# A change to a kernel

A Trainium2 kernel in Tile. Each change is traced through the code before it is run; then its result is given, and at the end why.

## The inputs

From the reference program:

~~~python
kernel_name = 'mk_flamingo_gated_d4_seqx_r8_c030b7'
~~~

The reference program's inputs, by name, type and shape:

~~~text
x: float32 [4, 256, 256]
ctx_512: float32 [4, 256, 64]
g_xattn: float32 [4]
g_ffn: float32 [4]
L0_xattn_W_k: float32 [64, 64]
L0_xattn_b_k: float32 [64]
L0_xattn_ln_gamma: float32 [256]
L0_xattn_ln_beta: float32 [256]
L0_ffn_gate_w: float32 [256, 8]
L0_ffn_gate_b: float32 [8]
L0_ffn_expert_w: float32 [8, 256, 256]
L0_ffn_expert_b: float32 [8, 256]
L1_xattn_Wq: float32 [256, 256]
L1_xattn_Wkv_expand: float32 [512, 64]
L1_xattn_Wout: float32 [256, 256]
L1_ffn_w_gate: float32 [1024, 256]
L1_ffn_w_up: float32 [1024, 256]
L1_ffn_w_down: float32 [256, 1024]
L2_xattn_Wq: float32 [64, 64]
L2_xattn_Wk: float32 [64, 64]
L2_xattn_gamma_raw: float32 []
L2_ffn_w12: float32 [8, 256, 256]
L2_ffn_w3: float32 [8, 256, 128]
L2_ffn_router_w: float32 [8, 256]
L2_ffn_expert_bias: float32 [8]
L2_ffn_sw1: float32 [1024, 256]
L2_ffn_sw2: float32 [1024, 256]
L2_ffn_sw3: float32 [256, 1024]
L3_ffn_W_router: float32 [8, 256]
L3_ffn_W_sgate: float32 [1, 256]
L3_ffn_Ws_gate_up: float32 [256, 1408]
L3_ffn_Ws_down: float32 [704, 256]
L3_ffn_We_gate_up: float32 [8, 256, 352]
L3_ffn_We_down: float32 [8, 176, 256]
~~~

## The kernel

This version passes the check below. Parts that the changes do not touch are left out, as marked.

~~~python
from contextlib import ExitStack, contextmanager
import numpy as np
import concourse.bass as bass
import concourse.tile as tile
from concourse import mybir
from concourse._compat import with_exitstack
from concourse.masks import make_identity
F32 = mybir.dt.float32
BF16 = mybir.dt.bfloat16
U32 = mybir.dt.uint32
AF = mybir.ActivationFunctionType
ALU = mybir.AluOpType
# ... lines 13 to 15 left out
P = 128
B, S, D, C = 4, 256, 256, 64
NT = B * S // P
HT = NT // 2
TH = HT * P
KC = D // P
E = 8
# ... lines 23 to 30 left out
ROUND = 12582912.0
# ... lines 32 to 39 left out
CHUNKS2S = [P] * (SH2 // P)
CHUNKS3S = [min(P, SH3 - c) for c in range(0, SH3, P)]
NB = (2 * B * S + E * (P - 1)) // P
@with_exitstack
def flamingo(ctx: ExitStack, tc: tile.TileContext, a: dict, out: bass.AP):
    nc = tc.nc
    const = ctx.enter_context(tc.tile_pool(name="const", bufs=1))
    wpool = ctx.enter_context(tc.tile_pool(name="wpool", bufs=10))
    xtp = ctx.enter_context(tc.tile_pool(name="xtp", bufs=2))
    xnp = ctx.enter_context(tc.tile_pool(name="xnp", bufs=10))
# ... lines 50 to 53 left out
    def psum(stage, singles, doubles):
        with ExitStack() as both:
            for n, bufs in ((1, singles), (2, doubles)):
                if bufs:
                    pools[n] = both.enter_context(
                        tc.tile_pool(name=f"ps{n}_{stage}", bufs=bufs, space=PSUM, reuse_waits="tile")
                    )
            yield
    def bank(dtype=F32):
        return pools[1].tile([P, 512 if dtype == F32 else 1024], dtype, tag="b1", name="b1")
# ... lines 64 to 67 left out
    def sm(shape, name, dtype=F32):
        return small.tile([P, *shape], dtype, tag=name, name=name)
# ... lines 70 to 85 left out
    kv1 = until_l1.enter_context(tc.tile_pool(name="kv1", bufs=1))
# ... lines 87 to 101 left out
    rows = const.tile([P, 2, D], F32, tag="rows", name="rows")
    nc.sync.dma_start(rows[:, 0, :], a["ln_gamma"].partition_broadcast(P))
    nc.sync.dma_start(rows[:, 1, :], a["ln_beta"].partition_broadcast(P))
    gates = const.tile([P, 2, 4], F32, tag="gates", name="gates")
    nc.sync.dma_start(gates[:, 0, :], a["g_xattn"].partition_broadcast(P))
    nc.sync.dma_start(gates[:, 1, :], a["g_ffn"].partition_broadcast(P))
    gam = const.tile([P, 1], F32, tag="gam", name="gam")
    nc.sync.dma_start(gam, a["gamma_raw"].partition_broadcast(P))
    nc.sync.dma_start(cw[:, CW_K1:], a["cw"][:, CW_K1:])
    router = const.tile([P, KC, 3 * E + 1], F32, tag="router", name="router")
    nc.sync.dma_start(router, a["router"])
    rbias = const.tile([P, 2, E], F32, tag="rbias", name="rbias")
    nc.sync.dma_start(rbias[:, 0, :], a["gate_b"].partition_broadcast(P))
    nc.sync.dma_start(rbias[:, 1, :], a["expert_bias"].partition_broadcast(P))
    ebias = const.tile([16, P], F32, tag="ebias", name="ebias")
    nc.sync.dma_start(ebias, a["expert_b"].rearrange("(p f) -> p f", p=16))
    raw = [[weights(a["l1_w0"][j], FF1) for j in range(2)]]
    ws0 = [weights(a["expert_w"][j], KC * 2 * D) for j in range(E // 2)]
    had = const.tile([P, P], F32, tag="had", name="had")
    nc.sync.dma_start(had, a["hadamard"])
    ident = const.tile([P, P], F32, tag="ident", name="ident")
    make_identity(nc, ident)
    ones = const.tile([P, P], F32, tag="ones", name="ones")
    nc.gpsimd.memset(ones, 1.0)
    iota = const.tile([P, E], F32, tag="iota", name="iota")
    nc.gpsimd.iota(iota, [[1, E]], base=0, channel_multiplier=0, allow_small_or_imprecise_dtypes=True)
    neghalf = const.tile([P, HT], F32, tag="neghalf", name="neghalf")
# ... lines 129 to 145 left out
    def normalized(h, mv, rstd, shift):
        tiles = []
        for i in range(HT):
            xn = xnp.tile([P, D], F32, tag="xn", name="xn")
            nc.scalar.activation(
                xn, x[h * HT + i], AF.Identity, bias=shift[:, i : i + 1], scale=rstd[:, i : i + 1]
            )
            tiles.append(xn)
        return tiles
    def layernorm(h):
# ... lines 156 to 164 left out
        tiles = []
        for i in range(HT):
            xn = xnp.tile([P, D], F32, tag="xn", name="xn")
            nc.vector.tensor_scalar(
                xn, x[h * HT + i], mv[:, i, 0:1], rstd[:, i : i + 1], ALU.subtract, ALU.mult
            )
            tiles.append(xn)
        return tiles
    def transposed(tiles):
        xt = xtp.tile([P, KC, TH], F32, tag="xnT", name="xnT")
        for kc in range(KC):
            pt = bank()
            for i, xn in enumerate(tiles):
                nc.tensor.transpose(pt[:, i * P : (i + 1) * P], xn[:, kc * P : (kc + 1) * P], ident)
            evac(xt[:, kc, :], pt)
        return xt
    def project(dst, lhs, rhs):
        for kc in range(KC):
            nc.tensor.matmul(dst, lhs(kc), rhs(kc), start=kc == 0, stop=kc == KC - 1)
    def route(xt, c0, n):
        pl = bank()[:, : HT * n].rearrange("p (t e) -> p t e", e=n)
        for i in range(HT):
            project(
                pl[:, i, :], lambda kc: xt[:, kc, i * P : (i + 1) * P], lambda kc: router[:, kc, c0 : c0 + n]
            )
        return pl
    def in_order(engine=mybir.EngineType.PE):
        return tc.manual_schedule(engines={engine})
    def top2(vals, hot):
        m8 = sm([HT, E], "top_m8")
        i8 = sm([HT, E], "top_i8", U32)
        for i in range(HT):
            nc.vector.max(out=m8[:, i, :], in_=vals[:, i, :])
            nc.vector.max_index(out=i8[:, i, :], in_max=m8[:, i, :], in_values=vals[:, i, :])
        at = sm([HT, 2], "top_at")
        nc.vector.tensor_copy(at, i8[:, :, 0:2])
        io = iota.unsqueeze(1).to_broadcast([P, HT, E])
# ... lines 202 to 208 stand in the diff
            nc.vector.tensor_add(mask[:, :NT, :], hot[:, 0], hot[:, 1])
            pr = bank()[:, : (NT + 1) * E].rearrange("p (t e) -> p t e", e=E)
            for t in (NT, *range(NT)):
                r = (t + 1) % (NT + 1)
                nc.tensor.matmul(
                    pr[:, r:, :], onesb, mask[:, t : t + 1, :].to_broadcast([P, NT + 1 - r, E]),
                    start=t == NT, stop=False, skip_group_check=True,
                )
            nc.tensor.matmul(pr, before, mask, start=False, stop=True, skip_group_check=True)
            nb = self.sm([E], "d_nb")
            nc.vector.tensor_scalar(nb, pr[:, NT, :], 1.0 / P, 0.5 - 0.5 / P, ALU.mult, ALU.add)
            nc.vector.tensor_scalar_add(nb, nb, ROUND)
            nc.vector.tensor_scalar(nb, nb, ROUND, None, ALU.subtract)
            before_e = self.sm([E, E], "d_before")
            nc.vector.tensor_mul(before_e, lower, nb.unsqueeze(1).to_broadcast([P, E, E]))
            first = self.sm([E], "d_first")
            nc.vector.tensor_reduce(first, before_e, AX.X, ALU.add)
            end = self.sm([E], "d_end")
            nc.vector.tensor_add(end, first, nb)
            nc.vector.tensor_scalar_mul(first, first, float(P))
            place = self.sm([NT, E], "d_place")
            nc.vector.tensor_tensor(place, pr[:, :NT, :], first.unsqueeze(1).to_broadcast([P, NT, E]), ALU.add)
            pick = self.sm([2, NT, E], "d_pick")
# ... lines 232 to 239 stand in the diff
                ALU.is_ge,
            )
            of = self.sm([NB], "d_expert")
# ... lines 243 to 249 stand in the diff
        def sm(self, shape, name, dtype=F32):
# ... lines 251 to 275 stand in the diff
                xbT = self.pool.tile([P, KC, P], F32, tag="d_xT", name="d_xT", bufs=3)
                evac(xbT.rearrange("p k t -> p (k t)"), pt)
                state[n] = w, xbT
            def up(n):
                w, xbT = state[n]
                pg = bank()[:, : 2 * ff]
                project(pg, lambda kc: xbT[:, kc, :], lambda kc: w[:, kc * 2 * ff : (kc + 1) * 2 * ff])
                hb = self.pool.tile([P, ff], F32, tag="d_h", name="d_h", bufs=3)
                nc.scalar.activation(hb, pg[:, :ff], AF.Silu)
                nc.vector.tensor_mul(hb, hb, pg[:, ff:])
                state[n] = w, hb
            def turn_round(n):
                w, hb = state[n]
                pt = bank()[:, : parts * P]
                for c in range(parts):
                    nc.tensor.transpose(pt[:hs, c * P : (c + 1) * P], hb[:, c * hs : (c + 1) * hs], ident)
                hbT = self.pool.tile([P, parts * P], F32, tag="d_hT", name="d_hT", bufs=3)
                evac(hbT[:hs], pt[:hs])
                state[n] = w, hbT
            def down(n):
                w, hbT = state.pop(n)
                po = bank()[:, :D]
                for c in range(parts):
                    c0 = KC * 2 * ff + c * D
                    nc.tensor.matmul(
                        po, hbT[:hs, c * P : (c + 1) * P], w[:hs, c0 : c0 + D], start=c == 0, stop=c == parts - 1
# ... lines 302 to 323 stand in the diff
            project(
                pg[side][:hs],
                lambda kc: w[:, (side * KC + kc) * hs : (side * KC + kc + 1) * hs],
# ... lines 327 to 333 stand in the diff
    class Sparse:
        def __init__(self, hid, name, sizes, router, scale, ff, parts):
            self.hid, self.name, self.router, self.scale = hid, name, router, scale
            self.ff, self.parts = ff, parts
# ... lines 338 to 347 stand in the diff
            half = slice(h * HT, (h + 1) * HT)
            self.router(h, xt, self.hot[:, :, half], self.combine[:, half])
        def shared(self, h, xt):
            ws = self.ws
            hT = self.hid.tile([P, SH2 // P, TH], F32, tag="hT", name="hT")
            for j, (w, hs) in enumerate(ws):
                swiglu(hT[:hs, j, :], w, hs, xt)
                yield
            for i in range(HT):
                po = bank()[:, :D]
                for j, (w, hs) in enumerate(ws):
                    nc.tensor.matmul(
                        po, hT[:hs, j, i * P : (i + 1) * P], w[:hs, 4 * hs : 4 * hs + D],
                        start=j == 0, stop=j == len(ws) - 1,
                    )
                add_scaled(h * HT + i, po, self.scale(h, i))
                yield
        def work(self, h, n):
# ... lines 366 to 373 stand in the diff
    graph = const.tile([P, NT, S], F32, tag="graph", name="graph")
    gsim = kv1.tile([P, NT, S], F32, tag="gsim", name="gsim")
    def graph_projections(qkT2):
        for side, c0 in enumerate((CW_Q2, CW_K2)):
            pk = bank()
            for i in range(2):
                nc.tensor.matmul(
# ... lines 381 to 384 left out
    def graph_scores(h, qkT2):
        ps = [bank().rearrange("p (i s) -> p i s", i=2) for _ in range(2)]
# ... lines 387 to 395 left out
    def graph_rounds():
        for t in range(NT):
            left = gsim[:, t, :]
            for k in range(0, TOPK2, 8):
                m8 = sm([8], "g_m8")
                nc.vector.max(out=m8, in_=left)
                if k + 8 < TOPK2:
                    work = kv1.tile([P, S], F32, tag="g_work", name="g_work", bufs=3)
                    nc.vector.match_replace(out=work, in_to_replace=m8, in_values=left, imm_value=LOWEST)
                    left = work
                    yield
            last = (TOPK2 - 1) % 8
            nc.vector.scalar_tensor_tensor(
                graph[:, t, :], gsim[:, t, :], m8[:, last : last + 1], graph[:, t, :], ALU.is_ge, ALU.mult
            )
            yield
    rounds = graph_rounds()
    def graph_rows(n):
        for _ in range(n):
            next(rounds, None)
    def graph_batch(b):
        pt = bank()
# ... lines 418 to 428 left out
    def keys1(j):
        pk = [bank() for _ in range(2)]
# ... lines 431 to 436 left out
        for i in range(2):
            src = pk[i].rearrange("p (h s) -> p h s", h=2)
            if i:
                nc.vector.tensor_scalar(dst[:, :, i, :], src, bk[:, C : C + 1], None, ALU.add)
            else:
                nc.scalar.activation(dst[:, :, i, :], src, AF.Identity, bias=bk[:, C : C + 1])
    def values1(h, it):
        pk = [bank()[:, : H1 * D1] for _ in range(2)]
# ... lines 445 to 454 left out
    wsums = [sm([2], "w_sum") for _ in range(3)]
# ... lines 456 to 461 left out
    def ternary_mean(n):
        pw = bank()[:, :2]
        nc.tensor.matmul(pw, ones, wsums[n], start=True, stop=True)
        m, r = mw[:, n : n + 1], rmw[:, n : n + 1]
        nc.vector.tensor_reduce(m, pw, AX.X, ALU.add)
        nc.vector.tensor_scalar(m, m, 1.0 / (FF1 * D), 1e-5, ALU.mult, ALU.max)
        nc.vector.reciprocal(r, m)
# ... lines 469 to 477 left out
    def choose(pl):
        lg = sm([HT, E], "r_lg")
        nc.vector.tensor_add(lg, pl, rbias[:, 0:1, :].to_broadcast([P, HT, E]))
        hot = sm([2, HT, E], "top_hot")
# ... lines 482 to 490 left out
    with tc.tile_pool(name="l0a", bufs=1) as lp:
# ... lines 492 to 530 left out
        def similarities(h, oT):
            sims = [[bank().rearrange("p (i s) -> p i s", i=2) for _ in range(2)] for _ in range(2)]
# ... lines 533 to 548 left out
        def factors(square):
            ve = sm([HT], "s0_ve")
            nc.vector.tensor_scalar(ve, square, 1.0 / (S * 256.0), 1e-6, ALU.mult, ALU.add)
# ... lines 552 to 554 left out
        def softmax0(pss, rstd, between=lambda: None):
# ... lines 556 to 559 left out
            for i in range(HT):
                nc.vector.scalar_tensor_tensor(
                    sim[:, i, :], pss[i // 2][:, i % 2, :], rstd[:, i : i + 1], rows[:, 1, :], ALU.mult, ALU.add
                )
                if i % 2:
# ... lines 565 to 567 left out
                    for k in (i - 1, i):
                        nc.scalar.activation(
                            sim[:, k, :], sim[:, k, :], AF.Exp, bias=nmax[:, k : k + 1], accum_out=ssum[:, k : k + 1]
# ... lines 571 to 574 left out
        def add0(h, sim, ssum):
            rec = sm([HT], "s0_rec")
            nc.vector.reciprocal(rec, ssum)
            nc.vector.tensor_scalar_mul(rec, rec, gate(0, 0))
            for i in range(HT):
                add_scaled(h * HT + i, sim[:, i, :], rec[:, i : i + 1])
        stats1 = statistics(1)
        eb_parts = tc.dram_tile([3, E * D], BF16, name="eb_parts")
        for n in range(3):
            eb_n = const.tile([16, P], BF16, tag=f"eb_{n}", name=f"eb_{n}")
# ... lines 585 to 588 left out
        eb = const.tile([P, 2 * D], BF16, tag="eb", name="eb")
# ... lines 590 to 599 left out
        weighted = softmax0(pss, rstd, lambda: oT.append(out_of(1, xt)))
# ... lines 601 to 609 left out
        pl = route(xt0, 0, E)
        weighted = softmax0(pss, rstd)
        counts0 = choose(pl)
        add0(1, *weighted)
    l1a = until_l1.enter_context(tc.tile_pool(name="l1a", bufs=2))
    identb = const.tile([P, P], BF16, tag="identb", name="identb")
    nc.vector.tensor_copy(identb, ident)
    onesb = const.tile([P, P], BF16, tag="onesb", name="onesb")
    nc.gpsimd.memset(onesb, 1.0)
    cmask = const.tile([P, 3, P], BF16, tag="cmask", name="cmask")
    nc.gpsimd.memset(cmask, 0.0)
    for blk in (0, 2):
        nc.gpsimd.affine_select(
# ... lines 623 to 632 stand in the diff
    )
    lower = const.tile([P, E, E], F32, tag="lower", name="lower")
    nc.gpsimd.memset(lower, 1.0)
    nc.gpsimd.affine_select(
        out=lower, in_=lower, pattern=[[1, E], [-1, E]], compare_op=ALU.is_ge, fill=0.0, base=-1,
        channel_multiplier=0,
    )
    block = const.tile([P, NB], F32, tag="block", name="block")
    nc.gpsimd.iota(block, [[1, NB]], base=0, channel_multiplier=0, allow_small_or_imprecise_dtypes=True)
    part = const.tile([P, 1], F32, tag="part", name="part")
    nc.gpsimd.iota(part, [[1, 1]], base=0, channel_multiplier=1, allow_small_or_imprecise_dtypes=True)
    in_l0f = until_l1.enter_context(ExitStack())
    l0f = in_l0f.enter_context(tc.tile_pool(name="l0f", bufs=2))
    def dense(i, xt, counts):
        pes = [bank() for _ in range(E // 2)]
        for j, pe in enumerate(pes):
            nc.tensor.matmul(
                pe, onesb[32 * j : 32 * j + 3, :], eb[32 * j : 32 * j + 3, :], start=True, stop=False
            )
        means = []
        for j, pe in enumerate(pes):
            for kc in range(KC):
                nc.tensor.matmul(
                    pe, xt[:, kc, i * P : (i + 1) * P], ws0[j][:, kc * 2 * D : (kc + 1) * 2 * D],
                    start=False, stop=kc == KC - 1,
                )
            if j % 2 == 0:
                re = l0f.tile([P, 4, D], F32, tag="re", name="re", bufs=3)
                means.append(re)
            for e in (2 * j, 2 * j + 1):
                nc.scalar.activation(
                    re[:, e % 4, :], pe[:, (e % 2) * D : (e % 2 + 1) * D], AF.Relu, scale=counts[:, i, e : e + 1]
# ... lines 665 to 672 left out
    def add_mean(t):
        add_scaled(t, means.pop(t), gate(1, 0))
    stats1 = statistics(1)
    shared_copies[0] = False
    wq = weights(a["l1_wq"], KC * 4 * P)
    raw += [[weights(a[f"l1_w{n}"][j], FF1) for j in range(2)] for n in (1, 2)]
    means = {}
    def ffn_tile(t, rounds, early=lambda: None):
        parts = dense(t % HT, *((xt0, counts0) if t < HT else (xt1, counts1)))
# ... lines 682 to 687 left out
        means[t] = sum_up(parts)
# ... lines 689 to 695 left out
    nc.scalar.activation(
        graph.rearrange("p t s -> p (t s)"), gsim.rearrange("p t s -> p (t s)"), AF.Sigmoid, scale=1.0 / 16.0
    )
    nc.scalar.activation(gam, gam, AF.Sigmoid)
# ... lines 700 to 703 left out
    pl = route(xt1, 0, E)
    part_of_keys(1)
    chosen = []
    def choose_and_clip():
        chosen.append(choose(pl))
# ... lines 709 to 716 left out
    stats1 = []
    ffn_tile(4, 2)
    ternary_mean(1)
    ternary_scale(1)
    ffn_tile(5, 5, lambda: ternary_clip(1))
    tiles1 = normalized(0, *stats1)
    ternary_round(1)
# ... lines 724 to 732 stand in the diff
            return slice(32 * n, 32 * (n + 1))
        def masked():
            pn = [bank() for _ in range(4)]
            for n in range(4):
                nc.tensor.matmul(
                    pn[n][:, : 3 * P].rearrange("p (a k) -> p a k", a=3)[:, 0::2, :], identb,
                    cmask[:, 0::2, :], start=True, stop=False,
                )
            return pn
        class Maxima:
            def __init__(self, b, xt):
                self.b = b
                tok = slice((b % 2) * S, (b % 2 + 1) * S)
                self.qT = lp.tile([P, 4, S], F32, tag="qT1", name="qT1", bufs=3)
                for j in range(4):
                    pq = bank()[:, :S]
                    project(
                        pq, lambda kc: wq[:, kc * 512 + j * P : kc * 512 + (j + 1) * P],
                        lambda kc: xt[:, kc, tok],
                    )
                    evac(self.qT[:, j, :], pq)
            def score(self, j):
                b, qT = self.b, self.qT
                pn = masked()
                for n in range(4):
                    nc.tensor.matmul(
                        pn[n][:, :P], qT[group(n), j, :P], kT[group(n), j, b * S : b * S + P],
                        start=False, stop=True,
                    )
                for n in range(4):
                    nc.tensor.matmul(
                        pn[n][:, P : 3 * P], qT[group(n), j, P:], kT[group(n), j, b * S : (b + 1) * S],
# ... lines 765 to 773 left out
                if j % 2:
                    m3 = self.m3
                    self.max = lp.tile([P, 2, 4, 2], F32, tag="max1", name="max1")
                    to = [self.max[:, qt].rearrange("p n j -> p j n") for qt in range(2)]
                    nc.vector.tensor_copy(to[0], m3[:, :, :, 0])
                    nc.vector.tensor_tensor(to[1], m3[:, :, :, 1], m3[:, :, :, 2], ALU.min)
            def late(self, j):
                if j % 2 == 0:
                    return
                pt = bank()[:, :S]
# ... lines 784 to 791 left out
        class Sums:
            def __init__(self, b, qT):
                self.b, self.qT = b, qT
                self.att = [lp.tile([P, H1, D1], F32, tag=f"att1_{qt}", name=f"att1_{qt}") for qt in range(2)]
            def score(self, j):
                b, qT = self.b, self.qT
                pn = [bank() for _ in range(4)]
                for n in range(4):
                    nc.tensor.matmul(
                        pn[n][:, : 2 * P], kT[group(n), j, b * S : b * S + P], qT[group(n), j, :],
                        start=True, stop=True, skip_group_check=True,
                    )
                for n in range(4):
                    nc.tensor.matmul(
                        pn[n][:, 2 * P : 3 * P], kT[group(n), j, b * S + P : (b + 1) * S], qT[group(n), j, P:],
# ... lines 807 to 809 left out
                for n in range(4):
                    nc.scalar.activation(self.pT[:, n, :], pn[n][:, : 3 * P], AF.Exp, scale=0.25)
                for blk in (0, 2):
                    diagonal = self.pT[:, :, blk * P : (blk + 1) * P]
                    nc.gpsimd.affine_select(
                        out=diagonal, in_=diagonal, pattern=[[0, 4], [1, P]], compare_op=ALU.is_ge, fill=0.0,
                        base=0, channel_multiplier=-1,
                    )
                return self.pT
            def sum(self, j, pT):
                b = self.b
                if j % 2 == 0:
                    self.acc = bank().rearrange("p (j q) -> p j q", j=2)
                for n in range(4):
                    nc.tensor.matmul(
                        self.acc[group(n), j % 2, :], va[:, 2 * b, 4 * j + n, :], pT[:, n, : 2 * P],
# ... lines 826 to 871 left out
        with ExitStack():
# ... lines 873 to 882 left out
            for n in range(steps + 5):
# ... lines 884 to 908 left out
                if n == 3:
                    tiles = normalized(1, *stats1)
# ... lines 911 to 919 left out
    with tc.tile_pool(name="l1f", bufs=2) as lp:
# ... lines 921 to 926 left out
        class Tile:
            def __init__(self, t, xq, gs, cs):
                self.t, self.xq, self.gs, self.cs = t, xq, gs, cs
# ... lines 930 to 937 left out
            def up(self):
                z = lp.tile([P, FF1], F32, tag="z", name="z", bufs=3)
                for c in range(2):
                    pg = []
# ... lines 942 to 947 left out
                    sil = t512("gs1")
# ... lines 949 to 966 left out
            def transform(self):
# ... lines 968 to 978 left out
                hs = sm([1], "q_hs")
                nc.vector.reciprocal(hs, hm)
                nc.vector.tensor_scalar(hs, hs, self.cs, 128.0, ALU.mult, ALU.mult)
                work = lp.tile([P, FF1], F32, tag="hwork", name="hwork")
# ... lines 983 to 995 left out
            def down(self):
# ... lines 997 to 1003 left out
                add_scaled(self.t, po, self.coef)
        def quantized(h):
            tiles = normalized(h, *statistics(h))
            amax = sm([HT], "q_amax")
            for i in range(HT):
                nc.vector.tensor_reduce(
                    amax[:, i : i + 1], tiles[i], AX.X, ALU.max, apply_absolute_value=True
# ... lines 1011 to 1013 left out
            nc.vector.reciprocal(qs, amax)
            nc.vector.tensor_scalar_mul(qs, qs, 128.0)
            gs = sm([HT], "q_gs")
            nc.vector.tensor_scalar(gs, amax, mw[:, 0:1], 1.0 / 128.0, ALU.mult, ALU.mult)
            cs = sm([HT], "q_cs")
            nc.vector.tensor_scalar(cs, amax, mw[:, 1:2], 1.0 / 4096.0, ALU.mult, ALU.mult)
            out = []
            for i in range(HT):
                q = lp.tile([P, D], BF16, tag="xq", name="xq", bufs=6)
                nc.scalar.activation(tiles[i], tiles[i], AF.Copy, bias=ROUND, scale=qs[:, i : i + 1])
                nc.vector.tensor_scalar(q, tiles[i], ROUND, 127.0, ALU.subtract, ALU.min)
                out.append(Tile(h * HT + i, q, gs[:, i : i + 1], cs[:, i : i + 1]))
            return out
        cg = const.tile([P, 2], F32, tag="cg", name="cg")
        nc.vector.tensor_scalar(cg[:, 1:2], gam, gate(0, 2), 0.5, ALU.mult, ALU.mult)
        nc.vector.tensor_scalar(cg[:, 0:1], gam, -1.0, 1.0, ALU.mult, ALU.add)
        nc.vector.tensor_mul(cg[:, 0:1], cg[:, 0:1], gate(0, 2))
        def mix_graph(t0, n):
# ... lines 1032 to 1042 left out
            nc.gpsimd.tensor_mul(factor, factor, cg[:, 0:1].to_broadcast([P, n]))
            nc.gpsimd.tensor_mul(shift, shift, factor)
            nc.gpsimd.tensor_scalar_add(factor, factor, 1.0)
            for i in range(n):
                xt = x[t0 + i]
                nc.scalar.activation(
                    xt, xt, AF.Identity, bias=shift[:, i : i + 1], scale=factor[:, i : i + 1]
                )
                add_scaled(t0 + i, graph[:, t0 + i, :], cg[:, 1:2])
        with in_order():
            todo = quantized(0)
            for n in range(NT + 4):
# ... lines 1055 to 1061 left out
                ):
                    if 0 <= n - lag < NT:
# ... lines 1064 to 1074 left out
    hid = ctx.enter_context(tc.tile_pool(name="hid", bufs=1))
# ... lines 1076 to 1079 left out
    def empty_queries():
        for b in range(len(qTs), len(qTs) + 2):
            qT = l3q.tile([P, 2, G3, S], F32, tag=f"qT3_{b}", name=f"qT3_{b}")
            nc.gpsimd.memset(qT, 0.0)
            qTs.append(qT)
    def router2(h, xt, hot, combine):
        nc.scalar.activation(combine, route(xt, E, E), AF.Sigmoid)
        sel = sm([HT, E], "r_lg")
        nc.vector.tensor_add(sel, combine, rbias[:, 1:2, :].to_broadcast([P, HT, E]))
        top2(sel, hot)
    in_l2f = ctx.enter_context(ExitStack())
    l2f = in_l2f.enter_context(tc.tile_pool(name="l2f", bufs=2))
    ffn2 = Sparse(hid, "ffn2", CHUNKS2S, router2, lambda h, i: gate(1, 2), RT2, 1)
    ffn2.choose(0, ffn2.turn(0, first2))
    ffn2.work(0, 2)
# ... lines 1095 to 1101 stand in the diff
    nc.vector.tensor_scalar_add(den, den, 1e-9)
    nc.vector.reciprocal(den, den)
    nc.vector.tensor_scalar_mul(den, den, gate(1, 2))
# ... lines 1105 to 1111 stand in the diff
    def group(k):
        return slice(32 * k, 32 * (k + 1))
    class Maxima:
        def __init__(self, b, xt):
            self.b = b
            self.units = [(ah, qt, g0) for ah in range(2) for qt in range(2) for g0 in (0, 2)]
            self.qT = qTs[b]
            self.max = l3q.tile([P, 2, 2, 4, G3], F32, tag="max3", name="max3", bufs=2)
            tok = slice((b % 2) * S, (b % 2 + 1) * S)
            for g in range(G3):
                for k in range(4):
                    f = 32 * k + D3 * g
                    nc.sync.dma_start(self.qT[32 * k : 32 * k + D3, :, g, :], xt[f : f + D3, :, tok])
        def score(self, u, k, pn, half):
            ah, qt, g0 = self.units[u]
            nc.tensor.matmul(
                pn[:, half * S : (half + 1) * S], self.qT[group(k), ah, g0 + half, qt * P : (qt + 1) * P],
                kT[group(k), ah, self.b * S : (self.b + 1) * S], start=True, stop=True,
# ... lines 1130 to 1136 left out
        def late(self, u):
            ah, qt, g0 = self.units[u]
            if qt and g0:
                pt = bank()[:, :S]
# ... lines 1141 to 1148 left out
    class Sums:
        def __init__(self, b, qT):
            self.b, self.qT = b, qT
            self.units = [(ah, g0, kt) for ah in range(2) for g0 in (0, 2) for kt in range(2)]
            self.att = [l3a.tile([P, H3, D3], F32, tag=f"att3_{qt}", name=f"att3_{qt}") for qt in range(2)]
            self.pT = {}
        def score(self, u, k, pn):
            ah, g0, kt = self.units[u]
            c = self.b * S + kt * P
            nc.tensor.matmul(
                pn, kT[group(k), ah, c : c + P], self.qT[group(k), ah, g0 : g0 + 2, :], start=True, stop=True
            )
        def reduce(self, u, k, pn):
            if u not in self.pT:
                self.pT[u] = l3a.tile([P, 4, 2 * S], F32, tag="pT3", name="pT3", bufs=3)
            nc.scalar.activation(self.pT[u][:, k, :], pn, AF.Exp, scale=D3**-0.5)
        def sum(self, u):
            ah, g0, kt = self.units[u]
            if kt == 0:
                self.acc = bank()
            pT = self.pT.pop(u)
            for k in range(4):
                nc.tensor.matmul(
                    self.acc[group(k), :], va[:, 2 * self.b + kt, 4 * ah + k, :], pT[:, k, :],
# ... lines 1173 to 1177 left out
        def late(self, u):
# ... lines 1179 to 1181 left out
            pt = bank()
# ... lines 1183 to 1188 left out
            nc.vector.reciprocal(rec, ov[:, :, :, :, D3 : D3 + 1])
            nc.vector.tensor_scalar_mul(rec, rec, gate(0, 3))
            for qt in range(2):
                to = self.att[qt].rearrange("p (a k g) d -> p a k g d", a=2, k=4)[:, ah, :, g0 : g0 + 2, :]
                nc.vector.tensor_mul(to, ov[:, qt, :, :, :D3], rec[:, qt].to_broadcast([P, 4, 2, D3]))
# ... lines 1194 to 1197 left out
    def matmul_set(m, mk, s, sk, u):
        ms, ss = {k: bank() for k in mk}, {k: bank() for k in sk}
# ... lines 1200 to 1204 left out
            m.score(u, k, ms[k], 1)
        for k in mk:
            m.reduce(u, k, ms[k])
        for k in sk:
            s.reduce(u, k, ss[k])
    def router3(h, xt, hot, combine):
        pl = route(xt, 2 * E, E + 1)
        nmax = sm([HT], "r_max")
# ... lines 1213 to 1219 stand in the diff
        nc.vector.tensor_reduce(den, combine, AX.X, ALU.add)
        nc.vector.reciprocal(den, den)
        nc.vector.tensor_mul(combine, combine, den.unsqueeze(2).to_broadcast([P, HT, E]))
        top2(combine, hot)
    def scale3(h, i):
        return sgate[:, h * HT + i : h * HT + i + 1]
    STEPS = 8 * (B + 1)
    ws3 = []
    def attention():
        mx, sums, after, behind = Maxima(0, xt3[0]), None, [], []
        for n in range(STEPS + 1):
# ... lines 1231 to 1234 left out
            if not last:
                mixed = mx is not None and sums is not None
                matmul_set(
                    mx, () if mx is None else (0, 1) if mixed else range(4),
                    sums, () if sums is None else (2, 3) if mixed else range(4), u,
# ... lines 1240 to 1249 left out
            if mx is not None:
                behind.append(lambda m=mx, u=u: m.late(u))
            if sums is not None:
                after.append(lambda s=sums, u=u: s.sum(u))
                behind.append(lambda s=sums, u=u: s.late(u))
            if u == 3 and b + 1 < B:
                if b % 2:
                    xt3[0] = transposed(normalized((b + 1) // 2, *statistics((b + 1) // 2)))
                following = Maxima(b + 1, xt3[0])
            yield n
    xt3 = [None]
# ... lines 1261 to 1280 stand in the diff
    l3a = in_l3a.enter_context(tc.tile_pool(name="l3a", bufs=2))
    va = l3a.tile([P, NT, KV3, 32], F32, tag="va3", name="va3", bufs=1)
    nc.sync.dma_start(va, a["l3_v"])
    empty_queries()
    sgate = hid.tile([P, NT], F32, tag="sgate", name="sgate")
    ffn3 = None
    for n in attended:
# ... lines 1288 to 1293 stand in the diff
            ffn3.choose(0, xt3[0])
# ... lines 1295 to 1313 stand in the diff
            pass
    for t in range(NT):
        nc.sync.dma_start(out[t // 2, (t % 2) * P : (t % 2 + 1) * P, :], x[t])
def _kc(w):
    n = w.shape[1]
    return w.reshape(KC, P, n).transpose(1, 0, 2).reshape(P, KC * n)
def _chunks(up_gate, down, sizes):
# ... lines 1321 to 1323 left out
    for j, hs in enumerate(sizes):
        out[j, :, : 2 * hs] = _kc(gate[:, c : c + hs])
        out[j, :, 2 * hs : 4 * hs] = _kc(up[:, c : c + hs])
        out[j, :hs, 4 * hs : 4 * hs + D] = down[c : c + hs]
        c += hs
    return out
def _blocks(up, down):
    n = up.shape[2]
    out = np.zeros((E, P, KC * n + down.shape[1] * D), np.float32)
    out[:, :, : KC * n] = up.reshape(E, KC, P, n).transpose(0, 2, 1, 3).reshape(E, P, KC * n)
    out[:, : down.shape[2], KC * n :] = down.transpose(0, 2, 1, 3).reshape(E, down.shape[2], -1)
    return out.reshape(E * P, -1)
def _layout(i):
# ... lines 1337 to 1344 left out
    for h in range(H1):
        rows = slice(h * D1, (h + 1) * D1)
        k0 = 32 * h
        cw[:, CW_K1 + k0 : CW_K1 + k0 + D1] = wkv[rows].T
        wq1[:, k0 : k0 + D1] = wq[rows].T
# ... lines 1350 to 1356 left out
    while had.shape[0] < P:
        had = np.block([[had, had], [had, -had]])
# ... lines 1359 to 1367 left out
    ew = i["L0_ffn_expert_w"].reshape(E // 2, 2, KC, P, D).transpose(0, 3, 2, 1, 4)
    a = {
# ... lines 1370 to 1377 left out
        "router": router.reshape(KC, P, -1).transpose(1, 0, 2),
# ... lines 1379 to 1382 left out
        "expert_w": ew.reshape(E // 2, P, KC * 2 * D),
# ... lines 1384 to 1386 left out
        "l1_w0": i["L1_ffn_w_gate"].T.reshape(KC, P, FF1),
        "l1_w1": i["L1_ffn_w_up"].T.reshape(KC, P, FF1),
        "l1_w2": i["L1_ffn_w_down"].T.reshape(2, 4, P, D).transpose(0, 2, 1, 3).reshape(2, P, FF1),
        "l3_kT": kT.reshape(2, P, B * S).transpose(1, 0, 2),
        "l3_v": va.reshape(NT, P, KV3, 32).transpose(1, 0, 2, 3),
        "ffn2_s": _chunks((i["L2_ffn_sw1"].T, i["L2_ffn_sw2"].T), i["L2_ffn_sw3"].T, CHUNKS2S),
        "ffn2_r": _blocks(w12.transpose(0, 2, 1), w3.transpose(0, 2, 1).reshape(E, 1, RT2, D)),
        "ffn3_s": _chunks((sgu[:, :SH3], sgu[:, SH3:]), i["L3_ffn_Ws_down"], CHUNKS3S),
# ... lines 1395 to 1397 left out
def kernel(**inputs):
    import concourse.bacc as bacc
    from concourse.bass_utils import run_bass_kernel_spmd
# ... lines 1401 to 1411 left out
~~~

## The check

Each version is built for the chip and then run in the instruction-level simulator with its race detector on. The run must end, and the outputs must be finite and agree with the reference within bounds. A version can fail by a data race, a semaphore race, a deadlock, NaN or inf, wrong values, a read of memory that it has not written, or a refusal by the build. The simulator fills memory that was never written with NaN and refuses most reads of bytes that still belong to an earlier tile. Tile gives a tile its slot at its first write; tiles of one tag take their slots in the order in which the code first writes them, while other ready work may be reordered; a deadlock over slots is found when the kernel is built. The race detector takes semaphore waits and drains, with what follows from them, as order. Queue order serves between TensorE's matmuls and transposes, except in the row-tile case below; on another engine it does not order a compute instruction's write after an earlier compute instruction's read, whatever the distance. It also counts as data races, when nothing orders them, two engines on one PSUM bank and 32-partition quadrant, reads included; two matmuls from different row tiles of one tiling mode into one bank and quadrant; and two Pool instructions in which different Q7 cores both read or both write the same 16 partitions, the cores being counted from each operand's start partition. A wait on an engine's compute instruction covers its earlier compute instructions. Most reads of SBUF or PSUM bytes last written under another tensor's name are refused, padding included.

## Change 1, to the kernel above

~~~diff
--- before.py
+++ after.py
@@ -202,7 +202,7 @@
         for n in range(2):
             nc.vector.tensor_tensor(hot[:, n], io, at[:, :, n : n + 1].to_broadcast([P, HT, E]), ALU.is_equal)
     class Dispatch:
-        def __init__(self, name, pool, hot, combine):
+        def __init__(self, name, pool, hot, combine, ff, parts):
             self.name, self.pool = name, pool
             mask = self.sm([NT + 1, E], "d_mask", BF16)
             nc.gpsimd.memset(mask[:, NT, :], 0.0)
@@ -232,8 +232,13 @@
             nc.vector.tensor_mul(pick, hot, place.unsqueeze(1).to_broadcast([P, 2, NT, E]))
             at = self.sm([2, NT], "d_at")
             nc.vector.tensor_reduce(at, pick, AX.X, ALU.add)
-            self.at = self.sm([2, NT], "d_row", U32)
-            nc.vector.tensor_copy(self.at, at)
+            at = at.rearrange("p n t -> p (n t)")
+            blk = self.sm([2 * NT], "d_blk")
+            nc.vector.tensor_scalar(blk, at, 1.0 / P, 0.5 / P - 0.5, ALU.mult, ALU.add)
+            nc.vector.tensor_scalar_add(blk, blk, ROUND)
+            nc.vector.tensor_scalar(blk, blk, ROUND, None, ALU.subtract)
+            spot = self.sm([2 * NT], "d_spot")
+            nc.vector.scalar_tensor_tensor(spot, blk, -float(P), at, ALU.mult, ALU.add)
             ended = self.sm([NB, E], "d_ended")
             nc.vector.tensor_tensor(
                 ended, block.unsqueeze(2).to_broadcast([P, NB, E]), end.unsqueeze(1).to_broadcast([P, NB, E]),
@@ -243,7 +248,28 @@
             nc.vector.tensor_reduce(of, ended, AX.X, ALU.add)
             nc.vector.tensor_scalar(of, of, float(E - 1), float(P), ALU.min, ALU.mult)
             self.of = self.sm([NB], "d_of", U32)
-            nc.vector.tensor_scalar(self.of, of, part, None, ALU.add)
+            nc.vector.tensor_copy(self.of, of)
+            width = KC * 2 * ff + parts * D
+            self.spots = []
+            for h in range(2):
+                w = pool.tile([P, width], F32, tag="d_w", name="d_w", bufs=6)
+                hot_spot = w.bitcast(BF16)[:, : NT * P].rearrange("p (i c) -> p i c", c=P)
+                nc.vector.tensor_tensor(
+                    hot_spot, spot[:, h * NT : (h + 1) * NT].unsqueeze(2).to_broadcast([P, NT, P]),
+                    column.unsqueeze(1).to_broadcast([P, NT, P]), ALU.is_equal,
+                )
+                self.spots.append(hot_spot)
+            w = pool.tile([P, width], F32, tag="d_w", name="d_w", bufs=6).bitcast(BF16)
+            in_block = w[:, : 2 * NT * NB].rearrange("p (i c) -> p i c", c=NB)
+            nc.vector.tensor_tensor(
+                in_block, blk.unsqueeze(2).to_broadcast([P, 2 * NT, NB]),
+                block.unsqueeze(1).to_broadcast([P, 2 * NT, NB]), ALU.is_equal,
+            )
+            self.pairs = w[:, 2 * NT * NB : 8 * NT * NB].rearrange("p (i v c) -> p i v c", v=3, c=NB)
+            nc.vector.tensor_tensor(
+                self.pairs, in_block.unsqueeze(2).to_broadcast([P, 2 * NT, 3, NB]),
+                pair.unsqueeze(3).to_broadcast([P, 2 * NT, 3, NB]), ALU.mult,
+            )
             nc.vector.tensor_mul(pick, hot, combine.unsqueeze(1).to_broadcast([P, 2, NT, E]))
             self.coef = self.sm([2, NT], "d_coef")
             nc.vector.tensor_reduce(self.coef, pick, AX.X, ALU.add)
@@ -251,25 +277,35 @@
             return self.pool.tile([P, *shape], dtype, tag=name, name=name, bufs=1)
         def indices(self, ap):
             return bass.IndirectOffsetOnAxis(ap=ap, axis=0)
-        def send(self, tiles):
-            for t, xn in enumerate(tiles):
-                for n in range(2):
-                    sent = nc.gpsimd.indirect_dma_start(
-                        out=rows_in, out_offset=self.indices(self.at[:, n, t : t + 1]), in_=xn, in_offset=None
-                    )
-                    if t + n:
-                        tc.declare_no_dep(sent.ins, group=self.name, reason="all pairs have rows of their own")
-                    tc.add_to_no_dep_group(self.name, sent.ins)
+        def invert(self):
+            pr = bank()[:, : 3 * NB]
+            for i in range(2 * NT):
+                nc.tensor.matmul(
+                    pr, self.spots[i // NT][:, i % NT, :], self.pairs[:, i].rearrange("p v c -> p (v c)"),
+                    start=i == 0, stop=i == 2 * NT - 1,
+                )
+            pr = pr.rearrange("p (v c) -> p v c", v=3)
+            tok = self.sm([NB], "d_tok")
+            nc.vector.tensor_copy(tok, pr[:, 1])
+            nc.vector.scalar_tensor_tensor(tok, pr[:, 0], float(P), tok, ALU.mult, ALU.add)
+            self.token = self.sm([NB], "d_token", U32)
+            nc.vector.tensor_copy(self.token, tok)
+            self.to = self.sm([NB], "d_to", U32)
+            nc.vector.scalar_tensor_tensor(self.to, pr[:, 2], float(NT * P), tok, ALU.mult, ALU.add)
         def experts(self, src, ff, parts):
             hs = ff // parts
             state = {}
             def load(n):
                 w = self.pool.tile([P, KC * 2 * ff + parts * D], F32, tag="d_w", name="d_w", bufs=6)
+                first = nc.values_load(
+                    self.of[0:1, n : n + 1], engines=[mybir.EngineType.SP], min_val=0, max_val=(E - 1) * P,
+                    skip_runtime_bounds_check_because="the number of experts is clamped to E - 1 above",
+                )
+                nc.sync.dma_start(w, src[bass.ds(first, P), :])
+                xb = self.pool.tile([P, D], F32, tag="d_x", name="d_x", bufs=5)
                 nc.gpsimd.indirect_dma_start(
-                    out=w, out_offset=None, in_=src, in_offset=self.indices(self.of[:, n : n + 1])
-                )
-                xb = self.pool.tile([P, D], F32, tag="d_x", name="d_x", bufs=5)
-                nc.sync.dma_start(xb, rows_in[n * P : (n + 1) * P, :])
+                    out=xb, out_offset=None, in_=rows_in, in_offset=self.indices(self.token[:, n : n + 1])
+                )
                 pt = bank()[:, :D]
                 for kc in range(KC):
                     nc.tensor.transpose(pt[:, kc * P : (kc + 1) * P], xb[:, kc * P : (kc + 1) * P], ident)
@@ -302,22 +338,27 @@
                     )
                 y = self.pool.tile([P, D], F32, tag="d_y", name="d_y", bufs=4)
                 evac(y, po)
-                nc.sync.dma_start(rows_out[n * P : (n + 1) * P, :], y)
+                sent = nc.gpsimd.indirect_dma_start(
+                    out=rows_out, out_offset=self.indices(self.to[:, n : n + 1]), in_=y, in_offset=None
+                )
+                if n:
+                    tc.declare_no_dep(sent.ins, group=self.name, reason="all pairs have rows of their own")
+                tc.add_to_no_dep_group(self.name, sent.ins)
             for step in range(NB + 3):
                 for lag, piece in enumerate((load, up, turn_round, down)):
                     if 0 <= step - lag < NB:
                         piece(step - lag)
         def collect(self):
+            rows = rows_out.rearrange("(n t p) d -> n t p d", t=NT, p=P)
             for t in range(NT):
+                y = self.pool.tile([P, 2, D], F32, tag="d_yt", name="d_yt", bufs=4)
+                nc.sync.dma_start(y, rows[1:, t].rearrange("n p d -> p n d"))
                 for n in range(2):
-                    y = self.pool.tile([P, D], F32, tag="d_yt", name="d_yt", bufs=8)
-                    nc.gpsimd.indirect_dma_start(
-                        out=y, out_offset=None, in_=rows_out, in_offset=self.indices(self.at[:, n, t : t + 1])
-                    )
-                    add_scaled(t, y, self.coef[:, n, t : t + 1])
+                    add_scaled(t, y[:, n], self.coef[:, n, t : t + 1])
                 yield
     def add_scaled(t, val, scale):
         nc.vector.scalar_tensor_tensor(x[t], val, scale, x[t], ALU.mult, ALU.add)
+    by_exp = [False]
     def swiglu(dst, w, hs, xt):
         pg = [bank(), bank()]
         for side in range(2):
@@ -327,7 +368,12 @@
                 lambda kc: xt[:, kc, :],
             )
         sil = t512("sil")
-        nc.scalar.activation(sil[:hs, :], pg[0][:hs], AF.Silu)
+        if by_exp[0]:
+            nc.scalar.activation(sil[:hs, :], pg[0][:hs], AF.Exp, scale=-1.0)
+            nc.vector.tensor_scalar_add(sil[:hs, :], sil[:hs, :], 1.0)
+            nc.vector.tensor_tensor(sil[:hs, :], pg[0][:hs], sil[:hs, :], ALU.mult)
+        else:
+            nc.scalar.activation(sil[:hs, :], pg[0][:hs], AF.Silu)
         nc.vector.tensor_mul(dst, pg[1][:hs], sil[:hs, :])
     def shared_weights(name, sizes):
         return [(weights(a[name + "_s"][j, :, : 4 * hs + D], 4 * hs + D), hs) for j, hs in enumerate(sizes)]
@@ -338,10 +384,12 @@
             self.ws = shared_weights(name, sizes)
             self.hot = hid.tile([P, 2, NT, E], F32, tag="hot", name="hot")
             self.combine = hid.tile([P, NT, E], F32, tag="combine", name="combine")
-            self.xns, self.pieces = [], []
+            self.pieces = []
         def turn(self, h, tiles):
             xt = transposed(tiles)
-            self.xns += tiles
+            for i, xn in enumerate(tiles):
+                t = h * HT + i
+                nc.sync.dma_start(rows_in[t * P : (t + 1) * P, :], xn)
             self.pieces.append(self.shared(h, xt))
             return xt
         def choose(self, h, xt):
@@ -366,8 +414,10 @@
             for _ in range(n):
                 next(self.pieces[h])
         def dispatch(self, pool):
-            self.disp = Dispatch(self.name, pool, self.hot, self.combine)
-            self.disp.send(self.xns)
+            self.disp = Dispatch(self.name, pool, self.hot, self.combine, self.ff, self.parts)
+        def left(self):
+            for h in range(2):
+                yield from self.pieces[h]
         def experts(self):
             self.disp.experts(a[self.name + "_r"], self.ff, self.parts)
     until_l1.enter_context(in_order())
@@ -623,10 +673,18 @@
             out=cmask[:, blk, :], in_=cmask[:, blk, :], pattern=[[-1, P]], compare_op=ALU.is_ge, fill=NEG,
             base=0, channel_multiplier=1,
         )
-    rows_in = tc.dram_tile([NB * P, D], F32, name="rows_in")
-    rows_out = tc.dram_tile([NB * P, D], F32, name="rows_out")
-    zero = const.tile([P, D], F32, tag="zero", name="zero")
-    nc.gpsimd.memset(zero, 0.0)
+    rows_in = tc.dram_tile([NT * P, D], F32, name="rows_in")
+    rows_out = tc.dram_tile([3 * NT * P, D], F32, name="rows_out")
+    column = const.tile([P, P], F32, tag="column", name="column")
+    nc.gpsimd.iota(column, [[1, P]], base=0, channel_multiplier=0, allow_small_or_imprecise_dtypes=True)
+    pair = const.tile([P, 2 * NT, 3], BF16, tag="pair", name="pair")
+    for i, (pattern, base, step) in enumerate(
+        (([[0, 2], [1, NT]], 0, 0), ([[0, 2], [0, NT]], 0, 1), ([[1, 2], [0, NT]], 1, 0))
+    ):
+        nc.gpsimd.iota(
+            pair[:, :, i].rearrange("p (n t) -> p n t", n=2), pattern, base=base, channel_multiplier=step,
+            allow_small_or_imprecise_dtypes=True,
+        )
     before = const.tile([P, P], BF16, tag="before", name="before")
     nc.gpsimd.affine_select(
         out=before, in_=onesb, pattern=[[1, P]], compare_op=ALU.is_ge, fill=0.0, base=-1, channel_multiplier=-1
@@ -724,9 +782,6 @@
     with ExitStack():
         lp = l1a
         wo = weights(a["l1_wo"], KC * D)
-        nc.sync.dma_start(
-            rows_in.rearrange("(n p) d -> p n d", p=P), zero.unsqueeze(1).to_broadcast([P, NB, D])
-        )
         def row(n):
             return slice(32 * n + D1, 32 * n + D1 + 1)
         def group(n):
@@ -1095,7 +1150,9 @@
     ffn2.choose(1, ffn2.turn(1, normalized(1, *statistics(1))))
     ffn2.work(0, 1)
     ffn2.dispatch(l2f)
-    ffn2.work(0, len(CHUNKS2S) + HT - 3)
+    ffn2.work(0, 2)
+    ffn2.disp.invert()
+    ffn2.work(0, 3)
     den = sm([NT], "r_den2")
     coef = ffn2.disp.coef
     nc.vector.tensor_add(den, coef[:, 0], coef[:, 1])
@@ -1105,7 +1162,6 @@
     nc.vector.tensor_mul(coef, coef, den.unsqueeze(1).to_broadcast([P, 2, NT]))
     nc.sync.dma_start(kT, a["l3_kT"])
     empty_queries()
-    ffn2.work(1, 1)
     ffn2.experts()
     def row(k):
         return slice(32 * k + D3, 32 * k + D3 + 1)
@@ -1213,7 +1269,9 @@
         nc.vector.tensor_reduce(nmax, pl[:, :, :E], AX.X, ALU.max, negate=True)
         nc.vector.tensor_tensor(combine, pl[:, :, :E], nmax.unsqueeze(2).to_broadcast([P, HT, E]), ALU.add)
         sg = sgate[:, h * HT : (h + 1) * HT]
-        nc.scalar.activation(sg, pl[:, :, E], AF.Sigmoid)
+        nc.scalar.activation(sg, pl[:, :, E], AF.Exp, scale=-1.0)
+        nc.vector.tensor_scalar_add(sg, sg, 1.0)
+        nc.vector.reciprocal(sg, sg)
         nc.vector.tensor_scalar_mul(sg, sg, gate(1, 3))
         nc.scalar.activation(combine, combine, AF.Exp)
         den = sm([HT], "r_den")
@@ -1261,20 +1319,17 @@
     attended = attention()
     with in_order(mybir.EngineType.DVE):
         back = ffn2.disp.collect()
-        for n, _ in enumerate(ffn2.pieces[1]):
-            if n < HT:
+        for n, _ in enumerate(ffn2.left()):
+            if 2 < n < 11:
                 next(back)
-            if n == HT - 1:
+            if n == 6:
                 ready = statistics(0)
-            if n == HT:
+            if n == 7:
                 tiles = normalized(0, *ready)
-            if n == HT + 1:
+            if n == 8:
                 xt3[0] = transposed(tiles)
-            if n > HT:
-                next(back, None)
-            if n > HT + 1:
-                for _ in range(2 if n % 2 else 1):
-                    next(attended)
+            if n > 8:
+                next(attended)
         for _ in back:
             pass
     in_l2f.close()
@@ -1288,6 +1343,7 @@
         if n == 8 * B - 5:
             ffn3 = Sparse(hid, "ffn3", CHUNKS3S, router3, scale3, RT3, 2)
             first3 = normalized(0, *statistics(0))
+            by_exp[0] = True
         if n == 8 * B:
             xt3[0] = ffn3.turn(0, first3)
         if n == 8 * B + 1:
@@ -1295,19 +1351,21 @@
         if n in (8 * B + 3, 8 * B + 5):
             ffn3.work(0, 1)
     in_l3a.close()
+    by_exp[0] = False
     l3f = ctx.enter_context(tc.tile_pool(name="l3f", bufs=2))
     ffn3.work(0, 2)
     ffn3.choose(1, ffn3.turn(1, normalized(1, *statistics(1))))
     ffn3.work(0, 1)
     ffn3.dispatch(l3f)
-    ffn3.work(0, len(CHUNKS3S) + HT - 5)
+    ffn3.work(0, 2)
+    ffn3.disp.invert()
     nc.vector.tensor_scalar_mul(ffn3.disp.coef, ffn3.disp.coef, gate(1, 3))
-    ffn3.work(1, 3)
+    ffn3.work(0, 2)
     ffn3.experts()
     with in_order(mybir.EngineType.DVE):
         back, done = ffn3.disp.collect(), 0
-        for n, _ in enumerate(ffn3.pieces[1]):
-            while done < min(NT, (7 * n + 5) // 5):
+        for n, _ in enumerate(ffn3.left()):
+            while done < min(NT, n - 2):
                 next(back)
                 done += 1
         for _ in back:
~~~

### Trace

1. The diff in order.
 - `Dispatch` gains `ff, parts`.
 - `d_row` is replaced by `blk`/`spot` through `ROUND`.
 - `self.of` becomes a plain copy. Three `d_w` tiles (bufs=6) are viewed as BF16 for `spots`, `in_block` and `pairs`.
 - `send` goes, and `invert` arrives with one PSUM bank, `d_tok`, `d_token` and `d_to`.
 - `load` reads weights by register offset and gathers `rows_in` by token. `down` scatters to `rows_out` by `self.to`.
 - `collect` reads plain rows into `d_yt` [P, 2, D].
 - `swiglu` gets a `by_exp` branch.
 - `turn` stores normalized rows in DRAM, and `left` chains the pieces.
 - `rows_in`, `rows_out`, `column` and `pair` are set up, and the zero fill is removed.
 - The work counts, the sigmoid in `router3` and the loops around `collect` change. `by_exp[0]` is set at n = 27 and cleared after `in_l3a.close()`.

2. Block and spot. NB = (2048 + 8·127)//128 = 3064//128 = 23. A pair at row `at` = 128b + s gives at/128 + 0.5/128 − 0.5 = b − 0.5 + (s + 0.5)/128. For s = 0 this is b − 0.496, and for s = 127 it is b + 0.496. Both round to b. Then `spot` = at − 128b = s, exact in fp32. At the last possible row, at = 2943 gives block 22 and spot 127, which stays inside the range.

3. Is the one-hot contraction the inverse? Index i = n·8 + t selects `self.spots[i // NT][:, i % NT, :]`, partition p = token within tile, column = spot. `pairs[:, i]` is [P, 3, 23], holding t, p or n + 1 where the block matches.
 - i = 0 carries t = 0 and n + 1 = 1. i = 9 carries t = 1 and n + 1 = 2. i = 15 carries t = 7 and n + 1 = 2.
 - All values up to 127 are exact in BF16. One spot/block pair has one contributor, so the sum is that value.
 - The output is 69 fp32 columns in one bank with start on i = 0, as the Trainium skill's PSUM page asks of a group's first matmul.
 - `tok` = 128t + p, and `to` = tok + 1024(n + 1), at most 3071. `rows_out` has 3072 rows. Indices stay inside.

4. Who writes the bytes of the new views? `hot_spot` covers 8·128 BF16 and is written whole. `in_block` covers 2·8·23 = 368 elements. `pairs` covers 368 to 1472, a length of 1104 = 16·3·23. Each is written before the matmul reads it. The width is 4·ff + parts·256 fp32, and 736 fp32 are needed; RT2 is defined in left-out lines, so that bound is not settled here. Three of six `d_w` slots are held until `invert`, which comes before `experts` in both layers, so the slots can be released.

5. Could the removed zero fill leave unwritten rows to be read? Empty places sum to t = p = 0 and n + 1 = 0, so their token is 0. `rows_in` row 0 is written by `turn`, as are all 1024 rows over h = 0 and 1. `collect` reads `rows[1:, t]`, that is rows 1024 to 3071. Every one of the 2048 pairs scatters to one of them. No unwritten row is read.

6. Do the scatters collide? Real pairs have distinct rows. Empty places repeat row 0 of `rows_out`, inside one DMA and across blocks declared free of dependence. The Trainium skill's DMA page says duplicate indices keep one writer's data. Row 0 lies in the first third, which `rows[1:]` never reads, so values are safe. How the detector treats run-time offsets is not shown, so a small doubt stays.

7. Registers and weights: `of` = min(count, 7)·128, at most 896 = (E−1)·P, matching `max_val`. `bass.ds(first, P)` takes 128 rows of the E·P row table. The earlier added `part` is now supplied by the row range. The weights are the same ones.

8. Loop in layer 2 to 3: `left` finishes `pieces[0]` before `pieces[1]`, so the single `hT` is reused in order. `next(back)` runs for n = 3..10, eight trips for NT = 8. By n = 6 tiles 0 to 3 are collected, then `ready = statistics(0)` follows. `xt3[0]` is ready at n = 8, and `attended` advances from n = 9. The piece total depends on SH2, which is left out.

9. Router 3: `sg` = exp(−x), then + 1, then `reciprocal`, giving 1/(1 + e^−x), which is the sigmoid. At x = 0 it is 1/2. The replacement holds.

10. `swiglu` with `by_exp[0]`: does it equal SiLU? The lines are `AF.Exp, scale=-1.0`, `tensor_scalar_add(..., 1.0)`, then `nc.vector.tensor_tensor(sil[:hs, :], pg[0][:hs], sil[:hs, :], ALU.mult)`. There is no reciprocal between. The result is x·(1 + e^−x), while SiLU is x/(1 + e^−x).
 - x = 1: 1.368 against 0.731.
 - x = −1: −3.718 against −0.269.
 - x = 0.1: 0.190 against 0.052.
 - Operands are legal, with one PSUM input and one SBUF, so neither the build nor a race stops it.

11. Is that branch reached? The flag is set at n = 8·4 − 5 = 27. `ffn3.turn(0, first3)` at n = 32 makes the generator. `ffn3.work(0, 1)` at n = 35 and 37 runs the first two chunks, and STEPS = 40, so both steps occur while the flag is True. Chunks 0 and 1 of `hT` for the 512 tokens of half 0 are wrong. They enter `po` in `shared`, and `add_scaled` adds them to `x` times `scale3`, straight into the output. Nothing later divides by (1 + e^−x)². The values stay finite for moderate x.

12. Weighing. The row inversion and the DRAM traffic agree by count, with a small doubt on row 0. The product in `swiglu` is certain on every schedule and puts errors of a factor of about four or more into two shared chunks of layer 3 for half the tokens. The gate's size could shrink the effect but hardly hide it. The forecast is finite outputs that differ from the reference.

Verdict before the run: it gives wrong values (chance of passing: 4 in 100).

### Result

The version failed with a data race.

~~~text
RaceCondition: Single-core race (core 0)
WRITE(rows_out_507) without proper synchronization with prior op WRITE(rows_out_507) that updates DMASW2_49 to 32, but this WRITE only waited on DMASW2_49 >= 16. Both are SDMA packets (numbered per (queue, engine) ring, over the whole run, in the order their producers registered them): prior is packets on SWDGE queue 0 (qPoolDynamic) engines 8,9,10,11,12,13,14,15 (#10 on engine 0); current is packets on SWDGE queue 0 (qPoolDynamic) engines 0,1,2,3,4,5,6,7,8,9,10,11,12,13,14,15 (#16 on engine 0): the two DMAs spray these bytes over their engines differently (or the simulator does not know which [cut]
Prior Instruction I-3796 :  PL DMACopy wait:S[DVE_49]>=711 out=[dt.float32@rows_out_507_set:[[256, 3072], [1, 256]]] in=[dt.float32@d_y_3792_set:[[256, 128], [1, 256]], dt.uint32@d_to_3668_set:[[23, 128], [1, 1]], R[Pool_last_index_3794]] queue=qPoolDynamic mode=Copy oob_is_err=True cce_op=AluOpType.bypass single_packet=False ant_dge_precooked=False  update:S[DMASW2_49]+=16
Current Instruction I-3889 :  PL DMACopy wait:S[Activation_49]>=369 out=[dt.float32@rows_out_507_set:[[256, 3072], [1, 256]]] in=[dt.float32@d_y_3885_set:[[256, 128], [1, 256]], dt.uint32@d_to_3668_set+3:[[23, 128], [1, 1]], R[Pool_last_index_3887]] queue=qPoolDynamic mode=Copy oob_is_err=True cce_op=AluOpType.bypass single_packet=False ant_dge_precooked=False  update:S[DMASW0_49]+=16
~~~

## Trying a fix

The prior write I-3796 reads `d_to` at column 0, so it is the scatter of block 0; the current I-3889 reads column 3, block 3. The prior raises DMASW2_49 to 32, but 16 is all that was waited for. The message is cut after its remark on engines. An empty place sums to zero in `pr`, so `self.to` is 0, and every partly filled block writes row 0 of `rows_out`. `declare_no_dep` claims distinct rows. The line that computes `self.to` makes that claim false. The repair here gives each empty place its own unread row; dropping the declaration would leave repeats inside one DMA. Separately, step 10's missing reciprocal in `swiglu` needs mending.

~~~diff
--- before.py
+++ after.py
@@ -292,5 +292,9 @@
             nc.vector.tensor_copy(self.token, tok)
             self.to = self.sm([NB], "d_to", U32)
-            nc.vector.scalar_tensor_tensor(self.to, pr[:, 2], float(NT * P), tok, ALU.mult, ALU.add)
+            spare = self.sm([NB], "d_expert")
+            nc.vector.tensor_scalar(spare, block, float(P), part, ALU.mult, ALU.add)
+            nc.vector.scalar_tensor_tensor(spare, pr[:, 2], 0.0, spare, ALU.is_equal, ALU.mult)
+            nc.vector.tensor_add(spare, spare, tok)
+            nc.vector.scalar_tensor_tensor(self.to, pr[:, 2], float(NT * P), spare, ALU.mult, ALU.add)
         def experts(self, src, ff, parts):
             hs = ff // parts
@@ -353,5 +357,5 @@
             for t in range(NT):
                 y = self.pool.tile([P, 2, D], F32, tag="d_yt", name="d_yt", bufs=4)
-                nc.sync.dma_start(y, rows[1:, t].rearrange("n p d -> p n d"))
+                nc.sync.dma_start(y, rows[3:, t].rearrange("n p d -> p n d"))
                 for n in range(2):
                     add_scaled(t, y[:, n], self.coef[:, n, t : t + 1])
@@ -372,4 +376,5 @@
             nc.scalar.activation(sil[:hs, :], pg[0][:hs], AF.Exp, scale=-1.0)
             nc.vector.tensor_scalar_add(sil[:hs, :], sil[:hs, :], 1.0)
+            nc.vector.reciprocal(sil[:hs, :], sil[:hs, :])
             nc.vector.tensor_tensor(sil[:hs, :], pg[0][:hs], sil[:hs, :], ALU.mult)
         else:
@@ -675,10 +680,10 @@
         )
     rows_in = tc.dram_tile([NT * P, D], F32, name="rows_in")
-    rows_out = tc.dram_tile([3 * NT * P, D], F32, name="rows_out")
+    rows_out = tc.dram_tile([5 * NT * P, D], F32, name="rows_out")
     column = const.tile([P, P], F32, tag="column", name="column")
     nc.gpsimd.iota(column, [[1, P]], base=0, channel_multiplier=0, allow_small_or_imprecise_dtypes=True)
     pair = const.tile([P, 2 * NT, 3], BF16, tag="pair", name="pair")
     for i, (pattern, base, step) in enumerate(
-        (([[0, 2], [1, NT]], 0, 0), ([[0, 2], [0, NT]], 0, 1), ([[1, 2], [0, NT]], 1, 0))
+        (([[0, 2], [1, NT]], 0, 0), ([[0, 2], [0, NT]], 0, 1), ([[1, 2], [0, NT]], 3, 0))
     ):
         nc.gpsimd.iota(
~~~

Empty places now take rows 128c + p, at most 2943. Real pairs take 3072 to 5119, inside the 5120 rows, and `collect` reads from 3072 on. All destinations are distinct, so the declaration is true. The `d_expert` slot is reused after its last reader, so no SBUF is added. `swiglu` now yields SiLU. The risks are a further race in the gathers or reads of `rows_out`, hidden so far, and left-out lines; a pass is likely. Chance of passing: 82 in 100.

The patched version passed the check.

The patched version passed, so distinct destination rows satisfy the race check, and the patch cures the fault. It was not run on a chip. No order is added and the scatters keep their overlap; the price is a `rows_out` of 5120 rows in place of 3072, and more vector work in `invert`. The reciprocal in `swiglu` is right by the algebra, but no run tested that hunk alone.

## Why change 1 failed

The rule that decides is the check's: two unordered writes to the same DRAM bytes are a race, even if nothing reads them. The Trainium skill's DMA page agrees that a shared queue does not order two writes. With 2944 places for 2048 pairs, 896 places are always empty and lie in at least seven blocks, so the collision does not depend on the input.

Before the change `send` scattered pairs only, each to a row of its own, and `rows_out` was written in separate ranges of 128 rows.

The second fault is one of values: SiLU is x/(1 + e^−x), so the sum has to be inverted before the product.

On a chip this race harms nothing: `rows[1:, t]` reads rows 1024 to 3071 only, so whichever write lands in row 0 is never used.

The trace in hindsight. Step 6 went wrong. It found that empty places repeat row 0 "across blocks declared free of dependence", then closed with "so values are safe" and left "a small doubt". That row 0 is unread settles the values, not the race. The skill rule cited there concerns duplicates within one DMA, while the two writes reported come from separate DMAs. The declared reason, set beside 2944 places and 2048 pairs, showed the collision as certain for any input.

The missing reciprocal of steps 10 and 11 is a real fault in the printed lines, and the patched version adds it. Its effect on the outputs was not run, because the race came first. Step 12 therefore ranked the faults wrongly. Its "factor of about four or more" is false too: the ratio is (1 + e^−x)², which is 4 at x = 0 but 1.368/0.731, about 1.87, at x = 1.

To carry over. When scatters are declared free of dependence because their rows are distinct, compute the index of the padding entries too, across all the DMAs. Rows that nothing reads still count as a race in this check.
